# A change to a kernel

A Trainium2 kernel in raw Bass for eight cores. Each change is traced through the code before it is run; then its result is given, and at the end why.

## The inputs

From the reference program:

~~~python
kernel_name = 'mk_seq_preln_d1_jaxref_1024_ff8b7b'
def setup_inputs(seed: int = 0):
    np.random.seed(seed)
    _w = jnp.asarray
    def _L0_attn_setup():
        import jax, jax.numpy as jnp
        import numpy as np
        D = 1024
        key = jax.random.key(seed)
        k0, k1, k2, k3 = jax.random.split(key, 4)
        x = jax.random.normal(k0, (4, 2048, D), dtype=jnp.float32)
        Wk = jax.random.normal(k1, (D, D), dtype=jnp.float32) * 0.02
        Wq = jax.random.normal(k2, (D, D), dtype=jnp.float32) * 0.02
        Wv = jax.random.normal(k3, (D, D), dtype=jnp.float32) * 0.02
        return {'x': x, 'Wk': Wk, 'Wq': Wq, 'Wv': Wv}
    _L0_attn_in = _L0_attn_setup()
    def _L0_ffn_setup():
        import jax, jax.numpy as jnp
        import numpy as np
        B, S, IN, OUT = (4, 8192, 1024, 1024)
        EPS = 1e-06
        def _xla_quantized_matmul(x2d, weight_q, weight_scale):
            amax = jnp.max(jnp.abs(x2d), axis=-1, keepdims=True)
            x_scale = jnp.maximum(amax, EPS) / 127.0
            x_q = jnp.clip(jnp.round(x2d / x_scale), -128, 127).astype(jnp.int8)
            acc = jax.lax.dot_general(x_q, weight_q, (((1,), (1,)), ((), ())), preferred_element_type=jnp.int32)
            return acc.astype(jnp.float32) * x_scale * weight_scale[None, :]
        key = jax.random.key(seed)
        k1, k2, k3, k4 = jax.random.split(key, 4)
        x = jax.random.normal(k1, (B, S, IN), dtype=jnp.float32)
        weight_q = jax.random.randint(k2, (OUT, IN), -128, 128, dtype=jnp.int32).astype(jnp.int8)
        weight_scale = jax.random.uniform(k3, (OUT,), dtype=jnp.float32, minval=0.001, maxval=0.01)
        bias = jax.random.normal(k4, (OUT,), dtype=jnp.float32) * 0.01
        return {'x': x, 'weight_q': weight_q, 'weight_scale': weight_scale, 'bias': bias}
    _L0_ffn_in = _L0_ffn_setup()
    _d = {
        "L0_attn_x": _L0_attn_in["x"],
        "L0_attn_Wk": _L0_attn_in["Wk"],
        "L0_attn_Wq": _L0_attn_in["Wq"],
        "L0_attn_Wv": _L0_attn_in["Wv"],
        "L0_ffn_weight_q": _L0_ffn_in["weight_q"],
        "L0_ffn_weight_scale": _L0_ffn_in["weight_scale"],
        "L0_ffn_bias": _L0_ffn_in["bias"],
    }
    _x0 = _d["L0_attn_x"]
    _d["L0_attn_x"] = jax.random.normal(jax.random.fold_in(jax.random.key(seed), 1), (8, 2048, 1024), dtype=_x0.dtype)
    del _x0
    return _d
~~~

## The kernel

This version passes the check below.

~~~python
import numpy as np
import ml_dtypes
from contextlib import ExitStack
import concourse.bass as bass
import concourse.mybir as mybir
from concourse.bass_utils import run_bass_kernel_spmd
F32 = mybir.dt.float32
BF16 = mybir.dt.bfloat16
I8 = mybir.dt.int8
AF = mybir.ActivationFunctionType
ALU = mybir.AluOpType
AX = mybir.AxisListType
S, D = 2048, 1024
NT = S // 128
KC = D // 128
C_RND = 12582912.0
NEG_MASK = -1.0e30
LN_EPS = 1e-5
Q_EPS = 1e-6
NQB = 6
NV = 2 * NT
NM = 2 * KC
NQ = 2 * KC
NF = 2 * KC
FPT = 4
NX = 6
NT0 = 4
NTA = 6
ORDER = [t for z in range(NT // 2) for t in (NT - 1 - z, z)]
LAGA = 2
LAG = 4
LATE = NT - LAG - 1
NTP = NT - 2
SEMS = (
    "d_ident", "d_wqt", "d_mask", "d_wsb", "d_bb",
    "d_wv0", "d_wv1", "d_wv2", "d_wv3", "d_wv4", "d_wv5", "d_wv6", "d_wv7", "d_wq0", "d_wq1", "d_wq2", "d_wq3",
    "d_wk0", "d_wk1", "d_wk2", "d_wk3",
    "d_x0", "d_x1", "d_x2", "d_x3", "d_x4", "d_x5",
    "d_xr0", "d_xr1", "d_y0", "d_y1", "d_AT0", "d_AT1", "d_xqT0", "d_xqT1",
    "s_eps", "s_bn", "s_stat", "s_ln", "s_rstd", "s_xn",
    "s_trx", "s_xnT0", "s_xnT", "s_grp", "s_evV", "s_evW", "s_evF0", "s_evF",
    "s_sc", "s_max", "s_bias", "s_exp", "s_lsum", "s_linv",
    "s_av", "s_x1", "s_x1b",
    "s_bn2", "s_stat2", "s_negm2", "s_ln2", "s_rstd2", "s_nmr2", "s_xn1",
    "s_amax", "s_xsc", "s_inv", "s_xqf", "s_rnd", "s_trq", "s_xqT", "s_xqTl",
    "s_ffn", "s_t2", "s_out", "s_outl", "s_cst",
)
def build_nc():
    nc = bass.Bass("TRN2", target_bir_lowering=False,
                   dynamic_dma_scratch_size=8192)
    x_h = nc.dram_tensor("x", [S, D], F32, kind="ExternalInput").ap()
    wqT_h = nc.dram_tensor("wqT", [D, D], F32, kind="ExternalInput").ap()
    wkT_h = nc.dram_tensor("wkT", [D, D], F32, kind="ExternalInput").ap()
    wv_h = nc.dram_tensor("wv", [D, D], F32, kind="ExternalInput").ap()
    wqt_h = nc.dram_tensor("wqt", [D, D], I8, kind="ExternalInput").ap()
    wsb_h = nc.dram_tensor("wsb", [128, D], F32, kind="ExternalInput").ap()
    bb_h = nc.dram_tensor("bb", [128, D], F32, kind="ExternalInput").ap()
    mask_h = nc.dram_tensor("mask", [128, 128], BF16, kind="ExternalInput").ap()
    ident_h = nc.dram_tensor("ident", [128, 128], BF16, kind="ExternalInput").ap()
    y_h = nc.dram_tensor("y", [S, D], F32, kind="ExternalOutput").ap()
    off = [(nc.sbuf_base + 31) & ~31]
    def at(name, shape, dtype):
        nbytes = int(np.prod(shape[1:])) * mybir.dt.size(dtype)
        nbytes = (nbytes + 31) & ~31
        h = nc.alloc_sbuf_tensor_at(name, shape, dtype, offset=off[0])
        off[0] += nbytes
        return h
    ident = at("ident_sb", [128, 128], BF16)
    mask = at("mask_sb", [128, 128], BF16)
    st1 = [at(f"st1_{i}", [128, 32], F32) for i in range(4)]
    eps = at("eps", [128, 8], F32)
    st3 = [at(f"st3_{i}", [128, 32], F32) for i in range(6)]
    wsb = at("wsb_sb", [128, D], F32)
    bb = at("bb_sb", [128, D], F32)
    xr = [at(f"xr{i}", [128, D], F32) for i in range(2)]
    xnT = at("xnT", [128, KC * S], BF16)
    Vt = at("Vt", [128, NT * D], BF16)
    R = off[0]
    wqTs = at("wqT_sb", [128, KC * D], BF16)
    wkTs = at("wkT_sb", [128, KC * D], BF16)
    off[0] = R
    QT = at("QT", [128, KC * S], BF16)
    R = off[0]
    wvs = at("wv_sb", [128, KC * D], BF16)
    off[0] = R
    wqt = at("wqt_sb", [128, KC * D], BF16)
    Wm = at("Wm", [128, KC * D], BF16)
    R = off[0]
    xbuf = [at(f"xbuf{i}", [128, D], F32) for i in range(NX)]
    xnbuf = [at(f"xnbuf{i}", [128, D], BF16) for i in range(3)]
    p12_top = off[0]
    off[0] = R
    A_sb = [at(f"A_sb{i}", [128, S], BF16) for i in range(2)]
    AT_sb = [at(f"AT_sb{i}", [128, NT, 128], BF16) for i in range(2)]
    x1 = [at(f"x1_{i}", [128, D], F32) for i in range(2)]
    x1b = [at(f"x1b{i}", [128, D], F32) for i in range(4)]
    xn1 = at("xn1", [128, D], F32)
    xqf = at("xqf", [128, D], F32)
    xq = [at(f"xq{i}", [128, D], BF16) for i in range(2)]
    xqT = [at(f"xqT{i}", [128, KC, 128], BF16) for i in range(2)]
    t2 = at("t2", [128, D], F32)
    outf = [at(f"outf{i}", [128, D], F32) for i in range(2)]
    top = max(off[0], p12_top)
    assert top <= nc.sbuf_top, f"SBUF overflow: {top} > {nc.sbuf_top}"
    nc.sbuf_base = top
    psBF = nc.alloc_psum_tensor("psBF", [128, 2048], BF16)
    psF1 = nc.alloc_psum_tensor("psF1", [128, 1024], F32)
    psF2 = nc.alloc_psum_tensor("psF2", [128, 1024], F32)
    psF3 = nc.alloc_psum_tensor("psF3", [128, 1024], F32)
    def psT(par):
        return psBF[:, par * 1024:(par + 1) * 1024]
    def psQ(b):
        t_ = (psF1, psF2, psF3)[b // 2]
        return t_[:, (b % 2) * 512:(b % 2 + 1) * 512]
    psS = (psF1, psF2)
    psMM = psF3
    psFF = psBF[:].bitcast(F32)
    psTQ = [psMM[:].bitcast(BF16)[:, 0:1024], psMM[:].bitcast(BF16)[:, 1024:2048]]
    def psFFN(j, sl):
        t_ = {LATE + 1: psF2[:], LATE + 2: psF1[:], NT - 1: psMM[:]}.get(j, psFF)
        return t_[:, sl * 512:(sl + 1) * 512]
    def xn1_of(h):
        return xn1[:] if h < NT - 1 else A_sb[0][:].bitcast(F32)
    def xqf_of(h):
        return xqf[:] if h < NT - 1 else A_sb[1][:].bitcast(F32)
    def x1b_of(h):
        return x1b[h % 4] if h < NT - 1 else xr[(NT - 2) % 2]
    def t2_of(j):
        if j in (LATE + 1, NT - 1):
            return AT_sb[1][:].rearrange("p c r -> p (c r)").bitcast(F32)
        return xn1[:] if j == LATE + 2 else t2[:]
    def xqT_of(j):
        return AT_sb[0][:, 0:KC, :] if j == NTP - 1 else xqT[j % 2][:]
    groups = [("v", t, sl) for sl in range(2) for t in range(NT0)]
    groups += [("v", t, sl) for t in range(NT0, NT) for sl in range(2)]
    groups += [("m", ac, sl) for sl in range(2) for ac in range(KC)]
    groups += [("q", c, b4) for b4 in (3, 0, 2, 1) for c in range(KC)]
    def grp_dst(kind, c, b4):
        if kind == "v":
            return Vt[:, c * D + b4 * 512: c * D + (b4 + 1) * 512]
        if kind == "m":
            return Wm[:, c * D + b4 * 512: c * D + (b4 + 1) * 512]
        return QT[:, c * S + b4 * 512: c * S + (b4 + 1) * 512]
    def grp_ops(kind, c, b4, kc):
        if kind == "v":
            return (xnT[:, kc * S + c * 128: kc * S + (c + 1) * 128],
                    wvs[:, (b4 * KC + kc) * 512: (b4 * KC + kc + 1) * 512])
        if kind == "m":
            return (wqTs[:, kc * D + c * 128: kc * D + (c + 1) * 128],
                    wkTs[:, kc * D + b4 * 512: kc * D + (b4 + 1) * 512])
        return (Wm[:, kc * D + c * 128: kc * D + (c + 1) * 128],
                xnT[:, kc * S + b4 * 512: kc * S + (b4 + 1) * 512])
    def halves(i):
        nch = ORDER[i] + 1
        return [(lo, min(lo + 8, nch)) for lo in range(0, nch, 8)]
    def nhalf(i):
        return sum(len(halves(n)) for n in range(i + 1))
    def half_left(i, k):
        for n in range(i - 1, -1, -1):
            if len(halves(n)) > k:
                return nhalf(n - 1) + k + 1
        return 0
    def wide(i):
        return sum(len(halves(n)) == 2 for n in range(i + 1))
    with ExitStack() as ctx:
        e = ctx.enter_context
        sem = {s: e(nc.semaphore(s)) for s in SEMS}
        def wait(eng, name, n):
            if n > 0:
                eng.wait_ge(sem[name], n)
        def wait_x(eng, t):
            eng.wait_ge(sem[f"d_x{t % NX}"], 16 * (t // NX + 1))
        def sync_program(sy):
            sy.dma_start(ident[:], ident_h).then_inc(sem["d_ident"], 16)
            for t in range(NT):
                if t in (4, 5):
                    sy.wait_ge(sem[f"d_wv{(4, 6)[t - 4]}"], 16)
                if t >= NX:
                    sy.wait_ge(sem["s_xn"], t - NX + 1)
                sy.dma_start(xbuf[t % NX][:], x_h[t * 128:(t + 1) * 128, :]).then_inc(
                    sem[f"d_x{t % NX}"], 16)
            sy.wait_ge(sem["d_wk3"], 16)
            sy.dma_start(mask[:], mask_h).then_inc(sem["d_mask"], 16)
            sy.dma_start(wsb[:], wsb_h).then_inc(sem["d_wsb"], 16)
            sy.dma_start(bb[:], bb_h).then_inc(sem["d_bb"], 16)
            for it in range(NT + LAG + 1):
                i, r, m, j = it, it - 1, it - LAGA - 1, it - LAG - 1
                if 0 <= r < NT:
                    tr = ORDER[r]
                    if r >= 2:
                        sy.wait_ge(sem["s_x1"], 2 * (r - 1))
                    sy.dma_start(xr[r % 2][:], x_h[tr * 128:(tr + 1) * 128, :]).then_inc(
                        sem[f"d_xr{r % 2}"], 16)
                if 0 <= m < NTP:
                    sy.wait_ge(sem["s_rnd"], m + 1)
                    if m == NTP - 1:
                        sy.wait_ge(sem["s_av"], 2 * (NT - 1))
                    elif m >= 2:
                        sy.wait_ge(sem["s_ffn"], 2 * (m - 1))
                    sy.dma_start_transpose(xqT_of(m), xq[m % 2][:]).then_inc(
                        sem[f"d_xqT{m % 2}"], 16)
                if 0 <= j < NT - 1:
                    tj = ORDER[j]
                    sy.wait_ge(sem["s_out"], j + 1)
                    sy.dma_start(y_h[tj * 128:(tj + 1) * 128, :], outf[j % 2][:]).then_inc(
                        sem[f"d_y{j % 2}"], 16)
                if i < NT:
                    nch = ORDER[i] + 1
                    sy.wait_ge(sem["s_exp"], nhalf(i))
                    if i >= 2:
                        sy.wait_ge(sem["s_av"], 2 * (i - 1))
                    sy.dma_start_transpose(AT_sb[i % 2][:, 0:nch, :],
                                           A_sb[i % 2][:, 0:nch * 128]).then_inc(
                        sem[f"d_AT{i % 2}"], 16)
            tj = ORDER[NT - 1]
            for sl in range(2):
                cols = slice(sl * 512, (sl + 1) * 512)
                sy.wait_ge(sem["s_outl"], sl + 1)
                sy.dma_start(y_h[tj * 128:(tj + 1) * 128, cols],
                             t2_of(NT - 1)[:, cols]).then_inc(sem[f"d_y{(NT - 1) % 2}"], 16)
            sy.wait_ge(sem["d_y0"], 16 * (NT // 2))
            sy.wait_ge(sem["d_y1"], 16 * (NT // 2 + 1))
        def gpsimd_program(g):
            def load_pair(w_sb, w_dram, p, name):
                g.dma_start(
                    w_sb[:, 2 * p * D:(2 * p + 2) * D].rearrange("p (c d) -> p c d", d=D),
                    w_dram[p * 256:(p + 1) * 256, :].rearrange("(c p) d -> p c d", p=128)
                ).then_inc(sem[name], 16)
            for p in range(8):
                g.dma_start(wvs[:, p * D:(p + 1) * D],
                            wv_h[p * 128:(p + 1) * 128, :]).then_inc(sem[f"d_wv{p}"], 16)
            wait_x(g, NT0 + 1)
            for p in range(4):
                load_pair(wqTs, wqT_h, p, f"d_wq{p}")
                load_pair(wkTs, wkT_h, p, f"d_wk{p}")
            g.wait_ge(sem["s_grp"], NV)
            g.dma_start(wqt[:].rearrange("p (c d) -> p c d", d=D),
                        wqt_h.rearrange("(c p) d -> p c d", p=128)).then_inc(sem["d_wqt"], 16)
            g.wait_ge(sem["d_bb"], 16)
            def add_bias(h):
                g.wait_ge(sem["s_x1"], 2 * (h + 1))
                if 4 <= h < NT - 1:
                    g.wait_ge(sem["s_out"], h - 3)
                g.tensor_add(x1b_of(h)[:], x1[h % 2][:], bb[:]).then_inc(sem["s_x1b"], 1)
            def add_out(j):
                g.wait_ge(sem["s_t2"], 2 * (j + 1))
                g.wait_ge(sem["s_x1b"], j + 1)
                if j >= 2:
                    g.wait_ge(sem[f"d_y{j % 2}"], 16 * (j // 2))
                g.tensor_add(outf[j % 2][:], t2_of(j), x1b_of(j)[:]).then_inc(sem["s_out"], 1)
            for i in range(LAGA, NT):
                add_bias(i - LAGA)
                if 0 <= i - LAG < LATE:
                    add_out(i - LAG)
            add_bias(NT - 2)
            add_bias(NT - 1)
            for j in range(LATE, NT - 1):
                add_out(j)
        def tensor_program(te):
            def transposes(t):
                te.wait_ge(sem["s_xn"], t + 1)
                wait(te, "s_xnT0", min(t - 1, NTA))
                wait(te, "s_xnT", t - 1 - NTA)
                for c in range(KC):
                    ins = te.transpose(psT(t % 2)[:, c * 128:(c + 1) * 128],
                                       xnbuf[t % 3][:, c * 128:(c + 1) * 128], ident[:])
                ins.then_inc(sem["s_trx"], 1)
            def bank_free(g):
                if g >= NQB:
                    if g - NQB < NV:
                        te.wait_ge(sem["s_evV"], g - NQB + 1)
                    else:
                        te.wait_ge(sem["s_evW"], g - NQB - NV + 1)
            def group(g):
                bank_free(g)
                for kc in range(KC):
                    lhsT, rhs = grp_ops(*groups[g], kc)
                    ins = te.matmul(psQ(g % NQB), lhsT, rhs, start=(kc == 0),
                                    stop=(kc == KC - 1))
                ins.then_inc(sem["s_grp"], 1)
            def six_groups(g0, names):
                for kc in range(KC):
                    if kc % 2 == 0:
                        for name in names:
                            te.wait_ge(sem[f"{name}{kc // 2}"], 16)
                    for g in range(g0, g0 + NQB):
                        if kc == 0:
                            bank_free(g)
                        lhsT, rhs = grp_ops(*groups[g], kc)
                        ins = te.matmul(psQ(g % NQB), lhsT, rhs, start=(kc == 0),
                                        stop=(kc == KC - 1))
                        if kc == KC - 1:
                            ins.then_inc(sem["s_grp"], 1)
            def idle_turns(n):
                for _ in range(n):
                    te.matmul(psQ(NQB - 1)[:, 0:128], ident[:], ident[:], start=True, stop=True)
            def first_values(sl, q, tiles):
                te.wait_ge(sem[f"d_wv{sl * 4 + q}"], 16)
                for t in tiles:
                    te.wait_ge(sem["s_xnT0"], t + 1)
                    g = sl * NT0 + t
                    if q == 0:
                        bank_free(g)
                    for kc in (2 * q, 2 * q + 1):
                        lhsT, rhs = grp_ops("v", t, sl, kc)
                        ins = te.matmul(psQ(g % NQB), lhsT, rhs, start=(kc == 0),
                                        stop=(kc == KC - 1))
                    if q == 3:
                        ins.then_inc(sem["s_grp"], 1)
            te.wait_ge(sem["d_ident"], 16)
            idle_turns(75)
            transposes(0)
            idle_turns(16)
            first_values(0, 0, (0,))
            idle_turns(18)
            first_values(0, 1, (0,))
            transposes(1)
            idle_turns(15)
            first_values(0, 0, (1,))
            first_values(0, 1, (1,))
            idle_turns(8)
            transposes(2)
            first_values(0, 2, (0, 1))
            first_values(0, 3, (0, 1))
            for q in range(4):
                first_values(0, q, (2,))
            transposes(3)
            first_values(1, 0, (0, 1, 2))
            first_values(1, 1, (0, 1, 2))
            for q in range(4):
                first_values(0, q, (3,))
            first_values(1, 0, (3,))
            first_values(1, 1, (3,))
            first_values(1, 2, (0, 1, 2, 3))
            first_values(1, 3, (0, 1))
            transposes(4)
            first_values(1, 3, (2, 3))
            for t in range(NT0, NT):
                if t < NTA:
                    te.wait_ge(sem["s_xnT0"], t + 1)
                else:
                    te.wait_ge(sem["s_xnT"], t + 1 - NTA)
                group(2 * t)
                if t + 1 < NT:
                    transposes(t + 1)
                group(2 * t + 1)
            six_groups(NV, ["d_wq", "d_wk"])
            for g in range(NV + NQB, NV + NM):
                group(g)
            te.wait_ge(sem["s_evW"], NM // 2)
            for g in range(NV + NM, NV + NM + NQ):
                if g == NV + NM + KC // 2:
                    te.wait_ge(sem["s_evW"], NM)
                group(g)
            def late_queries(f):
                if 2 <= f < FPT + 2:
                    te.wait_ge(sem["s_evF0"], f - 1)
                elif f >= 2:
                    te.wait_ge(sem["s_evF"], f - 1 - FPT)
                for kc in range(KC):
                    lhsT, rhs = grp_ops(*groups[NV + NM + NQ + f], kc)
                    ins = te.matmul(psFF[:, (f % 2) * 512:(f % 2 + 1) * 512], lhsT, rhs,
                                    start=(kc == 0), stop=(kc == KC - 1))
                ins.then_inc(sem["s_grp"], 1)
            def scores(i):
                ti = ORDER[i]
                for k, (lo, hi) in enumerate(halves(i)):
                    if i == 0:
                        te.wait_ge(sem["s_evW"], NM + NQ - 2 + 2 * k)
                    wait(te, "s_exp", half_left(i, k))
                    nb = (hi - lo) * 128
                    for kc in range(KC):
                        for b in range(0, nb, 512):
                            n = min(512, nb - b)
                            masked = lo + (b + n) // 128 == ti + 1
                            c0 = kc * S + lo * 128 + b
                            ins = te.matmul(psS[k][:, b:b + n],
                                            QT[:, kc * S + ti * 128: kc * S + (ti + 1) * 128],
                                            xnT[:, c0:c0 + n], start=(kc == 0),
                                            stop=(kc == KC - 1 and not masked))
                    if hi == ti + 1:
                        ins = te.matmul(psS[k][:, nb - 128:nb], ident[:], mask[:],
                                        start=False, stop=True)
                    ins.then_inc(sem["s_sc"], 1)
            def attend(h):
                nch = ORDER[h] + 1
                te.wait_ge(sem[f"d_AT{h % 2}"], 16 * (h // 2 + 1))
                for sl in range(2):
                    wait(te, "s_x1", 2 * (h - 1) + sl + 1)
                    for jj in range(nch):
                        ins = te.matmul(psMM[:, sl * 512:(sl + 1) * 512],
                                        AT_sb[h % 2][:, jj, :],
                                        Vt[:, jj * D + sl * 512: jj * D + (sl + 1) * 512],
                                        start=(jj == 0), stop=(jj == nch - 1))
                    ins.then_inc(sem["s_av"], 1)
            def feed_forward(j, sl, kcs=range(KC)):
                if kcs[0] == 0:
                    if j < NTP:
                        te.wait_ge(sem[f"d_xqT{j % 2}"], 16 * (j // 2 + 1))
                    else:
                        te.wait_ge(sem["s_xqT" if j == NTP else "s_xqTl"], 1)
                    if j <= LATE:
                        wait(te, "s_t2", 2 * (j - 1) + sl + 1)
                    elif j == NTP:
                        te.wait_ge(sem["s_t2"], 2 * LATE + sl + 1)
                    elif j < NTP:
                        te.wait_ge(sem["s_exp"], nhalf(NT - 1))
                for kc in kcs:
                    ins = te.matmul(psFFN(j, sl), xqT_of(j)[:, kc, :],
                                    wqt[:, kc * D + sl * 512: kc * D + (sl + 1) * 512],
                                    start=(kc == 0), stop=(kc == KC - 1))
                if kcs[-1] == KC - 1:
                    ins.then_inc(sem["s_ffn"], 1)
            def transpose_q(j):
                te.wait_ge(sem["s_x1"], 2 * NT)
                te.wait_ge(sem["s_rnd"], j + 1)
                for c in range(KC):
                    ins = te.transpose(psTQ[j - NTP][:, c * 128:(c + 1) * 128],
                                       xq[j % 2][:, c * 128:(c + 1) * 128], ident[:])
                ins.then_inc(sem["s_trq"], 1)
            te.wait_ge(sem["d_mask"], 16)
            te.wait_ge(sem["d_wqt"], 16)
            for i in range(NT):
                h, j = i - LAGA, i - LAG
                scores(i)
                if h >= 0:
                    attend(h)
                for f in range(i * FPT, min((i + 1) * FPT, NF)):
                    late_queries(f)
                if j == 0:
                    te.wait_ge(sem["s_evF"], NF - FPT)
                if 0 <= j < LATE:
                    feed_forward(j, 0)
                    feed_forward(j, 1)
            feed_forward(LATE, 0)
            attend(NT - 2)
            attend(NT - 1)
            feed_forward(LATE, 1)
            feed_forward(NTP - 2, 0)
            feed_forward(NTP - 2, 1)
            feed_forward(NTP - 1, 0)
            feed_forward(NTP - 1, 1, range(0, KC // 2))
            transpose_q(NT - 2)
            feed_forward(NTP - 1, 1, range(KC // 2, KC))
            feed_forward(NT - 2, 0)
            transpose_q(NT - 1)
            feed_forward(NT - 2, 1)
            feed_forward(NT - 1, 0)
            feed_forward(NT - 1, 1)
        def vector_program(v):
            v.memset(eps[:, 0:1], LN_EPS).then_inc(sem["s_eps"], 1)
            v.memset(eps[:, 2:3], C_RND).then_inc(sem["s_cst"], 1)
            v.memset(eps[:, 3:4], -C_RND).then_inc(sem["s_cst"], 1)
            def stats(t):
                stt = st1[t % 4]
                wait_x(v, t)
                for k in range(2):
                    v.bn_stats(stt[:, 6 * k:6 * k + 6],
                               xbuf[t % NX][:, k * 512:(k + 1) * 512]).then_inc(sem["s_bn"], 1)
                v.wait_ge(sem["s_bn"], 2 * t + 2)
                v.bn_aggr(stt[:, 12:14], stt[:, 0:12]).then_inc(sem["s_stat"], 1)
            def normalize(t):
                stt = st1[t % 4]
                v.wait_ge(sem["s_rstd"], t + 1)
                wait(v, "s_trx", t - 2)
                v.tensor_scalar(xnbuf[t % 3][:], xbuf[t % NX][:], stt[:, 12:13], stt[:, 17:18],
                                ALU.subtract, ALU.mult).then_inc(sem["s_xn"], 1)
            def copy_out(t):
                v.wait_ge(sem["s_trx"], t + 1)
                v.tensor_copy(
                    xnT[:].rearrange("p (c s) -> p c s", s=S)[:, :, t * 128:(t + 1) * 128],
                    psBF[:].rearrange("p (q c u) -> p q c u", q=2, u=128)[:, t % 2]
                ).then_inc(sem["s_xnT"], 1)
            for t in range(NT):
                stats(t)
                if t > NTA:
                    copy_out(t - 1)
                normalize(t)
            copy_out(NT - 1)
            for n, (kind, c, b4) in enumerate(groups[NV:NV + NM + NQ]):
                v.wait_ge(sem["s_grp"], NV + n + 1)
                v.tensor_copy(grp_dst(kind, c, b4), psQ((NV + n) % NQB)).then_inc(sem["s_evW"], 1)
            def row_max(i):
                stt = st3[i % 6]
                hv = halves(i)
                for k, (lo, hi) in enumerate(hv):
                    v.wait_ge(sem["s_sc"], nhalf(i - 1) + k + 1)
                    v.reduce_max(stt[:, k:k + 1], psS[k][:, 0:(hi - lo) * 128],
                                 axis=AX.X).then_inc(sem["s_max"], 1)
                v.wait_ge(sem["s_max"], nhalf(i))
                if len(hv) == 2:
                    v.tensor_scalar(stt[:, 2:3], stt[:, 0:1], stt[:, 1:2], -1.0 / 32.0,
                                    ALU.max, ALU.mult).then_inc(sem["s_bias"], 1)
                else:
                    v.tensor_scalar(stt[:, 2:3], stt[:, 0:1], -1.0 / 32.0, None,
                                    ALU.mult).then_inc(sem["s_bias"], 1)
            def row_sum(i):
                stt = st3[i % 6]
                v.wait_ge(sem["s_exp"], nhalf(i))
                if len(halves(i)) == 2:
                    v.tensor_scalar(stt[:, 4:5], stt[:, 4:5], stt[:, 5:6], None,
                                    ALU.add).then_inc(sem["s_lsum"], 1)
                    v.wait_ge(sem["s_lsum"], wide(i))
                v.reciprocal(stt[:, 6:7], stt[:, 4:5]).then_inc(sem["s_linv"], 1)
            def round_rows(m):
                v.wait_ge(sem["s_xqf"], m + 1)
                if m >= 2:
                    v.wait_ge(sem[f"d_xqT{m % 2}"], 16 * (m // 2))
                v.tensor_scalar(xq[m % 2][:], xqf_of(m), C_RND, C_RND,
                                ALU.add, ALU.subtract).then_inc(sem["s_rnd"], 1)
            def residual(h, sls=(0, 1)):
                hst = st3[h % 6]
                v.wait_ge(sem[f"d_xr{h % 2}"], 16 * (h // 2 + 1))
                v.wait_ge(sem["s_linv"], h + 1)
                wait(v, "s_x1b", h - 1)
                wait(v, "s_xn1", h - 1)
                for sl in sls:
                    cols = slice(sl * 512, (sl + 1) * 512)
                    v.wait_ge(sem["s_av"], 2 * h + sl + 1)
                    v.scalar_tensor_tensor(x1[h % 2][:, cols], psMM[:, cols], hst[:, 6:7],
                                           xr[h % 2][:, cols], ALU.mult,
                                           ALU.add).then_inc(sem["s_x1"], 1)
            def residual_stats(h):
                hst = st3[h % 6]
                for sl in range(2):
                    v.wait_ge(sem["s_x1"], 2 * h + sl + 1)
                    v.bn_stats(hst[:, 8 + 6 * sl:14 + 6 * sl],
                               x1[h % 2][:, sl * 512:(sl + 1) * 512]).then_inc(sem["s_bn2"], 1)
                v.wait_ge(sem["s_bn2"], 2 * h + 2)
                v.bn_aggr(hst[:, 20:22], hst[:, 8:20]).then_inc(sem["s_stat2"], 1)
                v.wait_ge(sem["s_stat2"], h + 1)
                v.tensor_scalar(hst[:, 22:23], hst[:, 20:21], -1.0, None,
                                ALU.mult).then_inc(sem["s_negm2"], 1)
            def scale_out(j, sl):
                cols = slice(sl * 512, (sl + 1) * 512)
                v.wait_ge(sem["d_wsb"], 16)
                if j <= LATE:
                    wait(v, "s_out", j)
                elif j == LATE + 1:
                    v.wait_ge(sem["s_av"], 2 * NT)
                elif j == LATE + 2:
                    v.wait_ge(sem["s_xqf"], NT - 1)
                else:
                    v.wait_ge(sem["s_out"], j - 2)
                v.wait_ge(sem["s_ffn"], 2 * j + sl + 1)
                v.scalar_tensor_tensor(t2_of(j)[:, cols], psFFN(j, sl), st3[j % 6][:, 27:28],
                                       wsb[:, cols], ALU.mult,
                                       ALU.mult).then_inc(sem["s_t2"], 1)
            def abs_max(h):
                v.wait_ge(sem["s_xn1"], h + 1)
                v.reduce_max(st3[h % 6][:, 26:27], xn1_of(h), axis=AX.X,
                             apply_absolute_value=True).then_inc(sem["s_amax"], 1)
            def scales(h):
                hst = st3[h % 6]
                v.wait_ge(sem["s_amax"], h + 1)
                v.tensor_scalar(hst[:, 27:28], hst[:, 26:27], Q_EPS, 1.0 / 127.0,
                                ALU.max, ALU.mult).then_inc(sem["s_xsc"], 1)
                v.wait_ge(sem["s_xsc"], h + 1)
                v.reciprocal(hst[:, 28:29], hst[:, 27:28]).then_inc(sem["s_inv"], 1)
            def quant_scale(h):
                abs_max(h)
                scales(h)
            def add_last(sl):
                j = NT - 1
                cols = slice(sl * 512, (sl + 1) * 512)
                v.wait_ge(sem["s_t2"], 2 * j + sl + 1)
                v.wait_ge(sem["s_x1b"], j + 1)
                v.tensor_add(t2_of(j)[:, cols], t2_of(j)[:, cols],
                             x1b_of(j)[:, cols]).then_inc(sem["s_outl"], 1)
            def copy_queries(f):
                v.wait_ge(sem["s_grp"], NV + NM + NQ + f + 1)
                v.tensor_copy(grp_dst(*groups[NV + NM + NQ + f]),
                              psFF[:, (f % 2) * 512:(f % 2 + 1) * 512]).then_inc(sem["s_evF0"], 1)
            for i in range(NT):
                h, m, j = i - LAGA, i - LAGA - 1, i - LAG
                row_max(i)
                if i == 0:
                    for f in range(FPT):
                        copy_queries(f)
                if m >= 0:
                    round_rows(m)
                if h >= 0:
                    residual(h)
                    residual_stats(h)
                row_sum(i)
                if 0 <= j < LATE:
                    scale_out(j, 0)
                    scale_out(j, 1)
                if 0 <= h < NT - LAGA - 1:
                    quant_scale(h)
            scale_out(LATE, 0)
            residual(NT - 2, (0,))
            abs_max(NT - 3)
            residual(NT - 2, (1,))
            scales(NT - 3)
            residual_stats(NT - 2)
            residual(NT - 1)
            residual_stats(NT - 1)
            quant_scale(NT - 2)
            scale_out(LATE, 1)
            quant_scale(NT - 1)
            scale_out(LATE + 1, 0)
            v.wait_ge(sem["s_trq"], 1)
            v.wait_ge(sem["s_ffn"], 2 * (NT - 3))
            v.tensor_copy(xqT_of(NT - 2).rearrange("p c r -> p (c r)"),
                          psTQ[0]).then_inc(sem["s_xqT"], 1)
            scale_out(LATE + 1, 1)
            for j in (LATE + 2, NT - 2, NT - 1):
                scale_out(j, 0)
                scale_out(j, 1)
            add_last(0)
            add_last(1)
        def scalar_program(s):
            s.wait_ge(sem["s_eps"], 1)
            s.activation(eps[:, 1:2], eps[:, 0:1], AF.Exp)
            def rstd(t):
                stt = st1[t % 4]
                s.wait_ge(sem["s_stat"], t + 1)
                s.activation(stt[:, 16:17], stt[:, 13:14], AF.Ln,
                             bias=eps[:, 0:1]).then_inc(sem["s_ln"], 1)
                s.wait_ge(sem["s_ln"], t + 1)
                s.activation(stt[:, 17:18], stt[:, 16:17], AF.Exp,
                             scale=-0.5).then_inc(sem["s_rstd"], 1)
            def copy_values(gs):
                for g in gs:
                    s.wait_ge(sem["s_grp"], g + 1)
                    s.copy(grp_dst(*groups[g]), psQ(g % NQB)).then_inc(sem["s_evV"], 1)
            def copy_out(t):
                s.wait_ge(sem["s_trx"], t + 1)
                s.copy(xnT[:].rearrange("p (c s) -> p c s", s=S)[:, :, t * 128:(t + 1) * 128],
                       psBF[:].rearrange("p (q c u) -> p q c u", q=2, u=128)[:, t % 2]
                       ).then_inc(sem["s_xnT0"], 1)
            for t in range(NT0):
                rstd(t)
                if t < NT0 - 1:
                    copy_out(t)
            copy_values((0, 1))
            copy_out(NT0 - 1)
            copy_values((2, 3))
            rstd(NT0)
            copy_values((4, 5))
            copy_out(NT0)
            rstd(NT0 + 1)
            copy_values((6, 7))
            copy_out(NT0 + 1)
            rstd(NT0 + 2)
            for t in range(NT0, NT):
                copy_values((2 * t, 2 * t + 1))
                if t + 3 < NT:
                    rstd(t + 3)
            def scale_rows(m):
                s.wait_ge(sem["s_inv"], m + 1)
                wait(s, "s_rnd", m)
                s.activation(xqf_of(m), xn1_of(m), AF.Identity,
                             scale=st3[m % 6][:, 28:29]).then_inc(sem["s_xqf"], 1)
            def scale_round(m):
                s.wait_ge(sem["s_inv"], m + 1)
                s.wait_ge(sem["s_cst"], 2)
                s.wait_ge(sem["s_rnd"], m)
                if m == NT - 1:
                    s.wait_ge(sem["d_AT1"], 16 * (NT // 2))
                s.activation(xqf_of(m), xn1_of(m), AF.Identity, scale=st3[m % 6][:, 28:29],
                             bias=eps[:, 2:3]).then_inc(sem["s_xqf"], 1)
                s.wait_ge(sem["s_xqf"], m + 1)
                s.wait_ge(sem[f"d_xqT{m % 2}"], 16 * (min(m, NTP) // 2))
                s.activation(xq[m % 2][:], xqf_of(m), AF.Identity,
                             bias=eps[:, 3:4]).then_inc(sem["s_rnd"], 1)
            def exps(i):
                stt = st3[i % 6]
                s.wait_ge(sem["s_bias"], i + 1)
                if i >= 2:
                    s.wait_ge(sem[f"d_AT{i % 2}"], 16 * (i // 2))
                for k, (lo, hi) in enumerate(halves(i)):
                    s.activation(A_sb[i % 2][:, lo * 128:hi * 128], psS[k][:, 0:(hi - lo) * 128],
                                 AF.Exp, scale=1.0 / 32.0, bias=stt[:, 2:3],
                                 accum_out=stt[:, 4 + k:5 + k]).then_inc(sem["s_exp"], 1)
            def normalize2(h):
                hst = st3[h % 6]
                s.wait_ge(sem["s_stat2"], h + 1)
                s.activation(hst[:, 23:24], hst[:, 21:22], AF.Ln,
                             bias=eps[:, 0:1]).then_inc(sem["s_ln2"], 1)
                s.wait_ge(sem["s_ln2"], h + 1)
                s.activation(hst[:, 24:25], hst[:, 23:24], AF.Exp,
                             scale=-0.5).then_inc(sem["s_rstd2"], 1)
                s.wait_ge(sem["s_rstd2"], h + 1)
                s.wait_ge(sem["s_negm2"], h + 1)
                s.activation(hst[:, 25:26], hst[:, 22:23], AF.Identity,
                             scale=hst[:, 24:25]).then_inc(sem["s_nmr2"], 1)
                s.wait_ge(sem["s_nmr2"], h + 1)
                if h < NT - 1:
                    wait(s, "s_xqf", h)
                else:
                    s.wait_ge(sem["d_AT0"], 16 * (NT // 2))
                s.activation(xn1_of(h), x1[h % 2][:], AF.Identity, scale=hst[:, 24:25],
                             bias=hst[:, 25:26]).then_inc(sem["s_xn1"], 1)
            def copy_queries(f):
                s.wait_ge(sem["s_grp"], NV + NM + NQ + f + 1)
                s.copy(grp_dst(*groups[NV + NM + NQ + f]),
                       psFF[:, (f % 2) * 512:(f % 2 + 1) * 512]).then_inc(sem["s_evF"], 1)
            for i in range(NT):
                h, m = i - LAGA, i - LAGA - 1
                if m >= 0:
                    scale_rows(m)
                exps(i)
                late = range(i * FPT, min((i + 1) * FPT, NF)) if i > 0 else ()
                for f in late[:FPT // 2]:
                    copy_queries(f)
                if h >= 0:
                    normalize2(h)
                for f in late[FPT // 2:]:
                    copy_queries(f)
            scale_round(NT - 3)
            normalize2(NT - 2)
            normalize2(NT - 1)
            scale_round(NT - 2)
            scale_round(NT - 1)
            s.wait_ge(sem["s_trq"], 2)
            s.wait_ge(sem["s_ffn"], 2 * (LATE + 1))
            s.copy(xqT_of(NT - 1).rearrange("p c r -> p (c r)"),
                   psTQ[1]).then_inc(sem["s_xqTl"], 1)
        block = e(nc.Block())
        block.sync(sync_program)
        block.gpsimd(gpsimd_program)
        block.tensor(tensor_program)
        block.vector(vector_program)
        block.scalar(scalar_program)
    return nc
_NC_CACHE = None
def _get_nc():
    global _NC_CACHE
    if _NC_CACHE is None:
        _NC_CACHE = build_nc()
    return _NC_CACHE
def kernel(L0_attn_x, L0_attn_Wk, L0_attn_Wq, L0_attn_Wv,
           L0_ffn_weight_q, L0_ffn_weight_scale, L0_ffn_bias):
    x = np.ascontiguousarray(np.asarray(L0_attn_x, dtype=np.float32))
    wkT = np.ascontiguousarray(np.asarray(L0_attn_Wk, dtype=np.float32).T)
    wqT = np.ascontiguousarray(np.asarray(L0_attn_Wq, dtype=np.float32).T)
    wv = np.ascontiguousarray(np.asarray(L0_attn_Wv, dtype=np.float32).reshape(
        4, 2, 128, 2, 512).transpose(3, 0, 2, 1, 4).reshape(D, D))
    wqt = np.ascontiguousarray(np.asarray(L0_ffn_weight_q).T)
    wsb = np.ascontiguousarray(np.broadcast_to(
        np.asarray(L0_ffn_weight_scale, dtype=np.float32)[None, :], (128, D)))
    bb = np.ascontiguousarray(np.broadcast_to(
        np.asarray(L0_ffn_bias, dtype=np.float32)[None, :], (128, D)))
    r = np.arange(128)
    mask = np.where(r[:, None] >= r[None, :], 0.0, NEG_MASK).astype(ml_dtypes.bfloat16)
    ident = np.eye(128).astype(ml_dtypes.bfloat16)
    nc = _get_nc()
    in_maps = [dict(x=x[b], wqT=wqT, wkT=wkT, wv=wv, wqt=wqt,
                    wsb=wsb, bb=bb, mask=mask, ident=ident) for b in range(8)]
    res = run_bass_kernel_spmd(nc, in_maps, core_ids=list(range(8)))
    out = np.stack([np.asarray(res.results[b]["y"]) for b in range(8)], axis=0)
    return out.astype(np.float32)
~~~

## The check

Each version is built for the chip and then run in the instruction-level simulator with its race detector on. The run must end, and the outputs must be finite and agree with the reference within bounds. A version can fail by a data race, a semaphore race, a deadlock, NaN or inf, wrong values, a read of memory that it has not written, or a refusal by the build. The simulator fills memory that was never written with NaN and refuses most reads of bytes that still belong to an earlier tile.

## Change 1, to the kernel above

~~~diff
--- before.py
+++ after.py
@@ -168,17 +168,20 @@
         def wait(eng, name, n):
             if n > 0:
                 eng.wait_ge(sem[name], n)
+        def pieces(n):
+            return n + min(n, NTA)
         def wait_x(eng, t):
             eng.wait_ge(sem[f"d_x{t % NX}"], 16 * (t // NX + 1))
         def sync_program(sy):
-            sy.dma_start(ident[:], ident_h).then_inc(sem["d_ident"], 16)
             for t in range(NT):
-                if t in (4, 5):
-                    sy.wait_ge(sem[f"d_wv{(4, 6)[t - 4]}"], 16)
+                if NT0 <= t < NT0 + 3:
+                    sy.wait_ge(sem[f"d_wv{(1, 4, 6)[t - NT0]}"], 16)
                 if t >= NX:
-                    sy.wait_ge(sem["s_xn"], t - NX + 1)
+                    sy.wait_ge(sem["s_xn"], pieces(t - NX + 1))
                 sy.dma_start(xbuf[t % NX][:], x_h[t * 128:(t + 1) * 128, :]).then_inc(
                     sem[f"d_x{t % NX}"], 16)
+                if t == 0:
+                    sy.dma_start(ident[:], ident_h).then_inc(sem["d_ident"], 16)
             sy.wait_ge(sem["d_wk3"], 16)
             sy.dma_start(mask[:], mask_h).then_inc(sem["d_mask"], 16)
             sy.dma_start(wsb[:], wsb_h).then_inc(sem["d_wsb"], 16)
@@ -226,6 +229,7 @@
                     w_sb[:, 2 * p * D:(2 * p + 2) * D].rearrange("p (c d) -> p c d", d=D),
                     w_dram[p * 256:(p + 1) * 256, :].rearrange("(c p) d -> p c d", p=128)
                 ).then_inc(sem[name], 16)
+            wait_x(g, 0)
             for p in range(8):
                 g.dma_start(wvs[:, p * D:(p + 1) * D],
                             wv_h[p * 128:(p + 1) * 128, :]).then_inc(sem[f"d_wv{p}"], 16)
@@ -258,13 +262,15 @@
                 add_out(j)
         def tensor_program(te):
             def transposes(t):
-                te.wait_ge(sem["s_xn"], t + 1)
-                wait(te, "s_xnT0", min(t - 1, NTA))
+                wait(te, "s_xnT0", 2 * min(t - 1, NTA))
                 wait(te, "s_xnT", t - 1 - NTA)
-                for c in range(KC):
-                    ins = te.transpose(psT(t % 2)[:, c * 128:(c + 1) * 128],
-                                       xnbuf[t % 3][:, c * 128:(c + 1) * 128], ident[:])
-                ins.then_inc(sem["s_trx"], 1)
+                n = 2 if t < NTA else 1
+                for hf in range(n):
+                    te.wait_ge(sem["s_xn"], pieces(t) + hf + 1)
+                    for c in range(hf * KC // n, (hf + 1) * KC // n):
+                        ins = te.transpose(psT(t % 2)[:, c * 128:(c + 1) * 128],
+                                           xnbuf[t % 3][:, c * 128:(c + 1) * 128], ident[:])
+                    ins.then_inc(sem["s_trx"], 1)
             def bank_free(g):
                 if g >= NQB:
                     if g - NQB < NV:
@@ -297,7 +303,7 @@
             def first_values(sl, q, tiles):
                 te.wait_ge(sem[f"d_wv{sl * 4 + q}"], 16)
                 for t in tiles:
-                    te.wait_ge(sem["s_xnT0"], t + 1)
+                    te.wait_ge(sem["s_xnT0"], 2 * t + q // 2 + 1)
                     g = sl * NT0 + t
                     if q == 0:
                         bank_free(g)
@@ -308,36 +314,31 @@
                     if q == 3:
                         ins.then_inc(sem["s_grp"], 1)
             te.wait_ge(sem["d_ident"], 16)
-            idle_turns(75)
+            idle_turns(72)
             transposes(0)
-            idle_turns(16)
+            idle_turns(40)
             first_values(0, 0, (0,))
-            idle_turns(18)
-            first_values(0, 1, (0,))
             transposes(1)
-            idle_turns(15)
+            idle_turns(6)
             first_values(0, 0, (1,))
-            first_values(0, 1, (1,))
-            idle_turns(8)
+            first_values(0, 1, (0, 1))
             transposes(2)
-            first_values(0, 2, (0, 1))
-            first_values(0, 3, (0, 1))
-            for q in range(4):
-                first_values(0, q, (2,))
+            first_values(0, 0, (2,))
+            first_values(0, 1, (2,))
+            idle_turns(6)
             transposes(3)
-            first_values(1, 0, (0, 1, 2))
-            first_values(1, 1, (0, 1, 2))
-            for q in range(4):
+            first_values(0, 2, (0, 1, 2))
+            for q in range(3):
                 first_values(0, q, (3,))
-            first_values(1, 0, (3,))
-            first_values(1, 1, (3,))
+            first_values(0, 3, (0, 1, 2, 3))
+            first_values(1, 0, (0, 1, 2, 3))
+            first_values(1, 1, (0, 1, 2, 3))
+            transposes(4)
             first_values(1, 2, (0, 1, 2, 3))
-            first_values(1, 3, (0, 1))
-            transposes(4)
-            first_values(1, 3, (2, 3))
+            first_values(1, 3, (0, 1, 2, 3))
             for t in range(NT0, NT):
                 if t < NTA:
-                    te.wait_ge(sem["s_xnT0"], t + 1)
+                    te.wait_ge(sem["s_xnT0"], 2 * (t + 1))
                 else:
                     te.wait_ge(sem["s_xnT"], t + 1 - NTA)
                 group(2 * t)
@@ -462,16 +463,25 @@
             def normalize(t):
                 stt = st1[t % 4]
                 v.wait_ge(sem["s_rstd"], t + 1)
-                wait(v, "s_trx", t - 2)
-                v.tensor_scalar(xnbuf[t % 3][:], xbuf[t % NX][:], stt[:, 12:13], stt[:, 17:18],
-                                ALU.subtract, ALU.mult).then_inc(sem["s_xn"], 1)
+                wait(v, "s_trx", pieces(t - 2) if t > 2 else 0)
+                n = 2 if t < NTA else 1
+                for hf in range(n):
+                    cols = slice(hf * D // n, (hf + 1) * D // n)
+                    v.tensor_scalar(xnbuf[t % 3][:, cols], xbuf[t % NX][:, cols], stt[:, 12:13],
+                                    stt[:, 17:18], ALU.subtract, ALU.mult).then_inc(sem["s_xn"], 1)
             def copy_out(t):
-                v.wait_ge(sem["s_trx"], t + 1)
+                v.wait_ge(sem["s_trx"], pieces(t + 1))
                 v.tensor_copy(
                     xnT[:].rearrange("p (c s) -> p c s", s=S)[:, :, t * 128:(t + 1) * 128],
                     psBF[:].rearrange("p (q c u) -> p q c u", q=2, u=128)[:, t % 2]
                 ).then_inc(sem["s_xnT"], 1)
-            for t in range(NT):
+            stats(0)
+            normalize(0)
+            stats(1)
+            stats(2)
+            normalize(1)
+            normalize(2)
+            for t in range(3, NT):
                 stats(t)
                 if t > NTA:
                     copy_out(t - 1)
@@ -626,23 +636,28 @@
                     s.wait_ge(sem["s_grp"], g + 1)
                     s.copy(grp_dst(*groups[g]), psQ(g % NQB)).then_inc(sem["s_evV"], 1)
             def copy_out(t):
-                s.wait_ge(sem["s_trx"], t + 1)
-                s.copy(xnT[:].rearrange("p (c s) -> p c s", s=S)[:, :, t * 128:(t + 1) * 128],
-                       psBF[:].rearrange("p (q c u) -> p q c u", q=2, u=128)[:, t % 2]
-                       ).then_inc(sem["s_xnT0"], 1)
-            for t in range(NT0):
-                rstd(t)
-                if t < NT0 - 1:
-                    copy_out(t)
+                for hf in range(2):
+                    cs = slice(hf * KC // 2, (hf + 1) * KC // 2)
+                    s.wait_ge(sem["s_trx"], 2 * t + hf + 1)
+                    s.copy(xnT[:].rearrange("p (c s) -> p c s", s=S)[:, cs,
+                                                                     t * 128:(t + 1) * 128],
+                           psBF[:].rearrange("p (q c u) -> p q c u", q=2, u=128)[:, t % 2, cs]
+                           ).then_inc(sem["s_xnT0"], 1)
+            rstd(0)
+            copy_out(0)
+            rstd(1)
+            rstd(2)
+            copy_out(1)
+            copy_out(2)
+            rstd(3)
+            copy_out(3)
             copy_values((0, 1))
-            copy_out(NT0 - 1)
+            rstd(4)
             copy_values((2, 3))
-            rstd(NT0)
-            copy_values((4, 5))
-            copy_out(NT0)
-            rstd(NT0 + 1)
-            copy_values((6, 7))
-            copy_out(NT0 + 1)
+            copy_out(4)
+            copy_values((4, 5, 6, 7))
+            rstd(5)
+            copy_out(5)
             rstd(NT0 + 2)
             for t in range(NT0, NT):
                 copy_values((2 * t, 2 * t + 1))
~~~

### Trace

1. Hunks in order.
- `pieces(n) = n + min(n, 6)`: new count helper.
- Sync: `ident` load moves behind x tile 0; `d_wv1/4/6` gate tiles 4, 5, 6; `s_xn` wait uses `pieces`.
- GpSimd: `wait_x(g, 0)` before the `wv` loads.
- `transposes`: tiles below 6 split in two halves, each with its own `s_xn` wait and `s_trx` increment, both into `psT(t % 2)`.
- `first_values`: waits `s_xnT0 >= 2t + q//2 + 1`; new order of calls; banks `psQ(g % 6)`, `s_grp`, `s_evV`.
- Main value loop: `s_xnT0 >= 2(t+1)`.
- Vector: `normalize` split in halves; `s_trx` waits use `pieces`; first three tiles reordered.
- Scalar: `copy_out` split in halves, two `s_xnT0` increments; prologue reordered.

2. Counts. `pieces(t)` is the number of `s_xn` and `s_trx` increments from tiles below t: 0, 2, ..., 12 for t = 0..6, then 13 at t = 7, 22 at t = 16. Sync at t = 6 waits `s_xn >= pieces(1) = 2`, both halves of `normalize(0)`, before refilling `xbuf[0]`. At t = 15 it waits `pieces(10) = 16`, tile 9 done, slot 3. `normalize(3)` waits `s_trx >= pieces(1) = 2`, all of `transposes(0)`, the reader of `xnbuf[0]`; `normalize(15)` waits `pieces(13) = 19`, tile 12 done. Vector `copy_out(6)` waits `pieces(7) = 13`, the single increment of tile 6. `transposes(2)` waits `s_xnT0 >= 2`, both halves of `copy_out(0)`; t = 7 waits 12 (tile 5); t = 8 also waits `s_xnT >= 1` (tile 6). These waits match their producers.

3. `first_values` and `xnT`. q = 0, 1 read kc 0..3 and wait `2t+1`, the first half copy (`cs` = 0..3). q = 2, 3 read kc 4..7 and wait `2t+2`. The second scalar half writes other kc columns of `xnT` than the first-half matmuls read, so that overlap is on disjoint bytes. Closed by `2 * t + q // 2 + 1`.

4. Group order. Does each group start at kc 0 and does `s_grp` count in group order? Slice 0: tile 0 gets q0, q1, q2, q3; tile 1 q0, q1, q2, q3; tile 2 likewise; tile 3 q0..q2 in the loop, then q3. `first_values(0, 3, (0, 1, 2, 3))` increments for g = 0, 1, 2, 3, and `first_values(1, 3, ...)` for g = 4..7. Banks: 0..3 for slice 0, then 4, 5, 0, 1. g = 6, 7 wait `s_evV >= 1, 2` from `copy_values((0, 1))`. `idle_turns` writes `psQ(5)`; the last call, `idle_turns(6)`, precedes the start of g = 5 in `first_values(1, 0, ...)`, and the Trainium skill ("PSUM — Partial Sum Buffer") states that matmuls complete in program order. No open group loses its bits.

5. Deadlock? x0 loads with no wait; GpSimd then issues the `wv` loads, so `d_wv1/4/6` arrive. Vector: `stats(0)`, `normalize(0)` needs `rstd(0)`. Scalar `copy_out(0)` needs `transposes(0)`, which needs only `s_xn` 1, 2 and `d_ident`. `rstd(1)`, `rstd(2)` need `stats(1)`, `stats(2)`, both issued before `normalize(1)`. `transposes(1)` follows; `copy_out(1)` releases `first_values(0, 0, (1,))`. `transposes(2)`, `copy_out(2)`, then `stats(3)`, `rstd(3)`, `normalize(3)`, `transposes(3)`, `copy_out(3)`. `copy_values((0, 1))` needs only slice 0. `rstd(4)` precedes `normalize(4)`, `transposes(4)` precedes `copy_out(4)`, and g = 4..7 finish without `copy_out(4)`. `rstd(5)` follows `copy_values((4, 5, 6, 7))`; `group(8)` needs `s_xnT0 >= 10` and `s_evV >= 3`; `transposes(5)` then meets `normalize(5)`; `copy_out(5)` gives 12. No cycle appears.

6. `st1` slots. `stats(4)` overwrites `st1[0][:, 12:14]`, read by `normalize(0)` and `rstd(0)`. `normalize(3)` waits `s_trx >= 2`, which descends from both halves of `normalize(0)`, which waited on `s_rstd >= 1`. `rstd(4)` writes column 17 after `s_stat >= 5`, later still. Ordered.

7. The transpose bank. `psBF` is [128, 2048] bf16, 4096 bytes a partition. `psT(par)` is 1024 bf16, 2048 bytes: one bank's worth for all eight chunks. With `psF1..3` at two banks each the total is all eight banks, so each `psT` is exactly one bank. For t = 0:
- hf = 0: `te.wait_ge(s_xn, 1)`, transposes c = 0..3 into bytes 0..1023, `s_trx` becomes 1.
- hf = 1: `te.wait_ge(s_xn, 2)`, transposes c = 4..7 into bytes 1024..2047 of the same bank, all 128 partitions.
- Scalar `copy_out(0)`, hf = 0: `s.wait_ge(sem["s_trx"], 2 * t + hf + 1)` passes at 1 and reads `[:, 0, 0:4]`, bytes 0..1023.

Is the scalar read ordered against the hf = 1 transposes? Their only wait is `s_xn >= 2`, which comes from the vector engine and does not depend on `copy_out(0)`. The `s_xnT0` wait at the top of `transposes` is evaluated once, is 0 or negative for t = 0, 1, and covers older tiles otherwise. The scalar side waits for 1, not 2. Neither orders the pair. In time they overlap naturally: the second `tensor_scalar` is issued right behind the first, so the hf = 1 transposes start as soon as hf = 0 is done, the moment the copy is released.

8. Do disjoint columns save it? The Trainium skill ("PSUM — Partial Sum Buffer") states that two engines on one bank and quadrant collide even at different addresses in the bank, that `PSUM_COLLISION` is raised and readers get wrong data, and that the guard must be by bank, not by address. A TensorE write and a ScalarE read meet here on all four quadrants. The passing version released the copy only after all eight transposes. The same pattern repeats for t = 1..5. Whether the race detector tracks banks rather than bytes is not printed; the check lists a PSUM bank conflict among data races.

9. Semaphore ambiguity. `s_xn` has only the vector engine, `s_trx` only TensorE, `s_xnT0` only ScalarE as incrementers. Each `d_x` slot has one DMA in flight, refilled behind `s_xn`. `d_ident` keeps its own semaphore. No wait can be met by a foreign increment.

10. Operands. The half slices are contiguous 512-column fp32 and bf16 views, and a [128, 4, 128] bf16 PSUM read at an aligned start by ScalarE, which is legal. No allocation changes.

11. Weighing. Counts, group order and progress all close. One fault stands: the first half of scalar `copy_out(t)` reads the `psT(t % 2)` bank while the second half of `transposes(t)` writes it, with no semaphore between them, first at tile 0. The ordering is missing on every schedule. The expected first failure is a PSUM bank conflict reported as a data race; a pass needs a detector blind to disjoint columns of one bank.

Verdict before the run: it fails with a data race (chance of passing: 22 in 100).

### Result

The version failed with a data race.

~~~text
PsumBankConflict: PSUM bank conflict (core 0): Activation READ(psBF) and the earlier PE WRITE(psBF) both use PSUM bank 0, partitions 0-31, and nothing orders them: the earlier instruction is PE instruction #80 and engine Activation is only synchronized with PE instructions through #76.
Prior Instruction I-493 :  PE Matmult out=[dt.bfloat16@psBF_set+896:[[2048, 128], [1, 128]]] in=[dt.bfloat16@ident_sb_43_set:[[128, 128], [1, 128]], dt.bfloat16@xnbuf0_74_set+896:[[1024, 128], [1, 128]]] start_tensor_calc=True stop_tensor_calc=True is_transpose=True tile_size=(128, 128) tile_position=(0, 0)  update:S[s_trx]++1
Current Instruction I-3394 : ACT TensorCopy out=[dt.bfloat16@xnT_60_set:[[16384, 128], [2048, 4], [1, 128]]] in=[dt.bfloat16@psBF_set:[[2048, 128], [1, 512]]]  update:S[s_xnT0]++1
~~~

## Trying a fix

Steps 7 and 8 found it: after 72 idle turns, PE #76 ends the first half, #80 the second, and the Activation copy waits only for #76. Both halves share bank 0. Giving each half its own bank, freed by its own copy, keeps the overlap for tiles 0 to 5.

~~~diff
--- before.py
+++ after.py
@@ -263,11 +263,12 @@
         def tensor_program(te):
             def transposes(t):
-                wait(te, "s_xnT0", 2 * min(t - 1, NTA))
                 wait(te, "s_xnT", t - 1 - NTA)
                 n = 2 if t < NTA else 1
                 for hf in range(n):
+                    wait(te, "s_xnT0", 2 * t - 1 + hf if t < NTA else 2 * NTA)
                     te.wait_ge(sem["s_xn"], pieces(t) + hf + 1)
-                    for c in range(hf * KC // n, (hf + 1) * KC // n):
-                        ins = te.transpose(psT(t % 2)[:, c * 128:(c + 1) * 128],
+                    for u in range(KC // n):
+                        c = hf * KC // n + u
+                        ins = te.transpose(psT(hf if t < NTA else t % 2)[:, u * 128:(u + 1) * 128],
                                            xnbuf[t % 3][:, c * 128:(c + 1) * 128], ident[:])
                     ins.then_inc(sem["s_trx"], 1)
@@ -642,5 +643,5 @@
                     s.copy(xnT[:].rearrange("p (c s) -> p c s", s=S)[:, cs,
                                                                      t * 128:(t + 1) * 128],
-                           psBF[:].rearrange("p (q c u) -> p q c u", q=2, u=128)[:, t % 2, cs]
+                           psBF[:].rearrange("p (q c u) -> p q c u", q=2, u=128)[:, hf, 0:KC // 2]
                            ).then_inc(sem["s_xnT0"], 1)
             rstd(0)
~~~

The copy of half 0 now reads bank 0 while TensorE writes bank 1. Half hf of tile t waits for s_xnT0 >= 2t - 1 + hf, the previous tile's copy of that bank; tiles from 6 on wait for 12. The new risk is a cycle from the tighter wait, but each copy_out(t) needs only transposes(t) and precedes transposes(t + 1) without needing it. A hidden second fault elsewhere remains possible. Chance of passing: 88 in 100.

The patched version passed the check.

The pass confirms that a bank for each half cures the fault without reordering the calls. The halves still overlap. Each transpose half of tiles 1 to 5 now waits for the previous tile's copy of its bank, but only the second halves of tiles 1 to 3 wait for more than TensorE had already waited for in the calls before; there an overlap is given up. The forecast's "needs only transposes(t)" is false: `copy_out(4)` also stands behind `copy_values((2, 3))`. The wait for 12 repeats one already made before `group(10)`. The patched version was not run on a chip.

## Why change 1 failed

The rule stands in the Trainium skill ("PSUM — Partial Sum Buffer"): two engines on one bank and quadrant collide even at disjoint columns, so the guard goes by bank. In the original kernel the single `s_trx` increment followed all eight transposes, so `s.wait_ge(sem["s_trx"], t + 1)` covered them all. A chip would be harmed when the two overlap: `PSUM_COLLISION`, status 1004, and mostly wrong reads (not run).

The trace in hindsight. One statement is false: step 8 says that the check lists a PSUM bank conflict among data races, but the check as printed names only "a data race"; it is the result that reports a PsumBankConflict as one. Steps 7 and 8 decided the case, and the message settles step 8's doubt: the detector reports two engines on one PSUM bank and quadrant with nothing ordering them, even at disjoint bytes. It also confirms that the two halves share a bank. Step 7's "In time they overlap naturally" was a guess about timing; the report rests on the missing order alone. The repeat for t = 1..5 follows from the code but is not shown in the message. The trace named no second fault, and the pass of the patched version showed none.

To carry over. When a PSUM producer and its evacuating copy are split into halves with separate semaphore increments, work out which bank and quadrants each half occupies. If both share a bank and a quadrant, the first copy is unordered against the second half's TensorE writes, disjoint columns or not, unless a further wait orders the pair.
